# A change to a kernel

A Trainium2 kernel in raw Bass. Each change is traced through the code before it is run; then its result is given, and at the end why.

## The inputs

From the reference program:

~~~python
kernel_name = 'mk_metaformer_d2_conv_nchw384_1a81e6'
~~~

The reference program's inputs, by name, type and shape:

~~~text
x: float32 [4, 384, 32, 32]
L0_conv_x_proj_weight: float32 [4, 44, 384]
L0_conv_dt_projs_weight: float32 [4, 384, 12]
L0_conv_dt_projs_bias: float32 [4, 384]
L0_conv_A_logs: float32 [1536, 16]
L0_conv_Ds: float32 [1536]
L0_conv_ln_weight: float32 [384]
L0_conv_ln_bias: float32 [384]
L0_ffn_c_fc_1: float32 [1536, 32]
L0_ffn_c_fc_2: float32 [1, 12]
L0_ffn_c_proj_1: float32 [32, 1536]
L0_ffn_c_proj_2: float32 [12, 1]
L1_conv_in_proj_w: float32 [1536, 384]
L1_conv_conv_w: float32 [768, 4]
L1_conv_conv_b: float32 [768]
L1_conv_x_proj_w: float32 [56, 768]
L1_conv_dt_proj_w: float32 [768, 24]
L1_conv_dt_proj_b: float32 [768]
L1_conv_A_log: float32 [768, 16]
L1_conv_D: float32 [768]
L1_conv_out_proj_w: float32 [384, 768]
L1_conv_ln_gamma: float32 [384]
L1_conv_ln_beta: float32 [384]
L1_ffn_gate_w: float32 [384, 4]
L1_ffn_gate_b: float32 [4]
L1_ffn_w1: float32 [4, 384, 1536]
L1_ffn_b1: float32 [4, 1536]
L1_ffn_w2: float32 [4, 1536, 384]
L1_ffn_b2: float32 [4, 384]
~~~

## The kernel

This version passes the check below. Parts that the changes do not touch are left out, as marked.

~~~python
from contextlib import ExitStack
import numpy as np
import concourse.bass as bass
import concourse.mybir as mybir
ALU = mybir.AluOpType
ACT = mybir.ActivationFunctionType
AX = mybir.AxisListType
F32 = mybir.dt.float32
F32R = mybir.dt.float32r
BF16 = mybir.dt.bfloat16
EXP_LN, GELU, SILU = "natural_log_exp_and_others", "gelu_and_others", "silu_and_others"
P = 128
# ... lines 13 to 34 left out
SLICES = HT // SLICE
# ... lines 36 to 66 left out
def load_weights(p, m, st, image):
    nc, io = p.nc, p.io
    with nc.Block() as block:
        @block.sync
        def _(eng):
            eng.dma_start(m.ident[:, :], io["ident"]).then_inc(st.small, 16)
# ... lines 73 to 89 left out
        def _(eng):
            eng.memset(m.eps5[:, :], 1e-5).then_inc(st.own, 1)
            eng.memset(m.eps6[:, :], 1e-6).then_inc(st.own, 1)
            eng.wait_ge(st.small, 16 * 6)
            eng.tensor_scalar(m.minus_mean[:, :], m.mean_mat[:, :], -1.0, None, ALU.mult).then_inc(st.own, 1)
            eng.tensor_tensor(m.less_mean[:, :], m.ident[:, :], m.mean_mat[:, :], ALU.subtract).then_inc(st.own, 1)
            for kt in range(CT):
                a = VEC["c2"][0] + kt
                eng.tensor_scalar(m.kin[:, kt, :], m.kmask[:, kt, :], m.vec[:, a:a + 1], None,
                                  ALU.mult).then_inc(st.own, 1)
            eng.tensor_tensor(m.kout[0:2 * RANK, :], m.emask[0:2 * RANK, :], m.c2p[0:2 * RANK, :],
                              ALU.mult).then_inc(st.own, 1)
            eng.wait_ge(st.exped, 2)
            eng.tensor_scalar(m.A0[:, :], m.A0[:, :], -1.0, None, ALU.mult).then_inc(st.own, 1)
            eng.tensor_scalar(m.A1[:, :], m.A1[:, :], -1.0, None, ALU.mult).then_inc(st.own, 1)
            d = m.vec[:, VEC["D0"][0]:VEC["D0"][1]].rearrange("p (k t) -> p t k", t=CT)
            eng.tensor_reduce(m.Dsum[:, :], d, AX.X, ALU.add).then_inc(st.own, 1)
# ... lines 107 to 111 left out
def layer_norm(p, m, st, src, dst, sq, rstd, eps, loaded):
    nc, ps = p.nc, m.ps
    with nc.Block() as block:
# ... lines 115 to 118 left out
        def _(eng):
            for c in range(NH):
                eng.wait_ge(loaded[c], 16)
                for k in range(CT):
                    mm = eng.matmul(ps[:, c, :], m.mean_mat[:, :], src[:, k, cols(c)], start=k == 0, stop=k == CT - 1)
# ... lines 124 to 130 left out
        def _(eng):
            for c in range(NH):
                eng.wait_ge(st.mean, c + 1)
                for k in range(CT):
                    eng.tensor_tensor(dst[:, k, cols(c)], src[:, k, cols(c)], ps[:, c, :],
# ... lines 136 to 153 left out
def lane_scans(p, m, st, directions, lanes, rows, turn=None, load_ahead=None, norms=None):
    nc, ps, low = p.nc, m.ps, m.low
    STEPS = len(lanes) * N
    TILES = len(lanes) // len(directions)
    SLOTS, RING, CRING, BRING, HELD, LEAD, LAG = 2, 4, 4, 3, 4, 2, 3
# ... lines 159 to 177 left out
    def by_pool(s):
        return s % N not in OWN
    tensor_before = [0]
    pool_before = [0]
    for step in range(STEPS):
        tensor_before.append(tensor_before[-1] + by_tensor(step))
        pool_before.append(pool_before[-1] + by_pool(step))
    pool_drives = [step for step in range(STEPS) if not by_tensor(step)]
    def led(s):
        return s - tensor_before[s]
    def pooled(s):
        return pool_before[s]
    def own(s):
        return s - pool_before[s]
    add_order = [a for b in range(STEPS + LAG) for a in ([b - LAG] if b >= LAG and by_pool(b - LAG) else []) +
                 ([b] if b < STEPS and not by_pool(b) else [])]
    place = {a: k + 1 for k, a in enumerate(add_order)}
    own_steps = [step for step in range(STEPS) if not by_pool(step)]
    pool_steps = [step for step in range(STEPS) if by_pool(step)]
    first_add = {step // N: step for step in reversed(add_order)}
    all_added = {step // N: place[step] for step in add_order}
    builds_at, built, before_first = {}, {}, []
    halves = 0
    for d in range(len(directions)):
        begin = d * TILES * N - N + BUILD_AT if d else -2
        for k, n in enumerate(STATES):
            for half in range(2):
                at = begin + 2 * k + half
                (builds_at.setdefault(at, []) if at >= 0 else before_first).append((d, n, half))
                halves += 1
            built[d, n] = halves
    def flat(bank):
        return ps[:, bank:bank + NH, :].rearrange("p c n -> p (c n)")
    def slot(s):
        return flat(2 + 2 * (s % SLOTS))
    def block_of(k):
        return slice(k * P, (k + 1) * P)
    def in_bank(bank, k):
        return ps[:, bank + k // (HALF // P), k % (HALF // P) * P:(k % (HALF // P) + 1) * P]
# ... lines 217 to 246 left out
    def vacated(eng, s):
        if s >= SLOTS:
            old = s - SLOTS
            if by_pool(old):
                eng.wait_ge(st.scanned, old + 1)
            else:
                eng.wait_ge(st.prod, own(old) + 1)
    with nc.Block() as block:
        @block.sync
        def _(eng):
# ... lines 257 to 268 left out
            def load_c(s):
                d = lanes[s // N].direction
                if s >= CRING:
                    old = s - CRING
                    if by_pool(old):
                        eng.wait_ge(st.pooled, pooled(old) + 1)
                    else:
                        eng.wait_ge(st.prod, own(old) + 1)
# ... lines 277 to 283 left out
            def store_norm(j):
                eng.wait_ge(norms.st.normed, j + 1)
                eng.dma_start(norms.to[j // NH][:, :, cols(j % NH)], centred).then_inc(norms.st.stored, 16)
# ... lines 287 to 313 left out
        def _(eng):
# ... lines 315 to 338 left out
            def norm_left(i):
                if ends_norm[i] is not None:
                    eng.wait_ge(norms.st.logged, ends_norm[i] + 1)
                elif centres[i]:
                    eng.wait_ge(norms.st.centred, i // 2 * CT + len(centres[i]))
            def project(i, c):
# ... lines 345 to 349 left out
                for k, src in enumerate(x.kts):
                    mm = eng.matmul(ps[0:BC + x.rank, WORK + c, :], x.wx(k), src[:, cols(c)], start=k == 0,
                                    stop=k == len(x.kts) - 1)
                mm.then_inc(st.projected, 1)
            def turn_b(d):
# ... lines 355 to 357 left out
                for k in range(TT):
                    mm = eng.matmul(ps[:, WORK + 1 if d else 0, k * N:(k + 1) * N], low[0:N, block_of(k)], m.ident[0:N, 0:N],
# ... lines 360 to 374 left out
            def turn_du(i):
# ... lines 376 to 378 left out
                for k in range(TT):
                    mm = eng.matmul(in_bank(WORK, k), m.du[:, i % 2, block_of(k)], m.ident[:, :], start=k % (HALF // P) == 0,
                                    stop=True, is_transpose=True, skip_group_check=True)
                mm.then_inc(st.du_turned, 1)
            def drive(s):
# ... lines 384 to 386 left out
                vacated(eng, s)
                for k in range(TT):
                    mm = eng.matmul(in_bank(2 + 2 * (s % SLOTS), k), m.du_turned[i % 2][:, block_of(k)],
                                    diagonal(n)[:, block_of(k)], start=k % (HALF // P) == 0, stop=True, skip_group_check=True)
                mm.then_inc(st.driven, 1)
            def add(s):
                i = s // N
                if by_pool(s):
                    src = m.held[pooled(s) % HELD]
                    eng.wait_ge(st.pooled, pooled(s) + 1)
                else:
                    src = prod
                    eng.wait_ge(st.prod, own(s) + 1)
# ... lines 400 to 404 left out
                for k in range(TT):
                    mm = eng.matmul(in_bank(0, k), src[:, block_of(k)], m.ident[:, :],
                                    start=s == first_add[i] and k % (HALF // P) == 0, stop=place[s] == all_added[i],
                                    is_transpose=True, skip_group_check=True)
                mm.then_inc(st.summed, 1)
            def back(i):
# ... lines 411 to 417 left out
                for k in range(TT):
                    mm = eng.matmul(in_bank(WORK, k), m.du[:, i % 2, block_of(k)], m.ident[:, :], start=k % (HALF // P) == 0,
# ... lines 420 to 426 left out
            for s in range(STEPS + LAG):
# ... lines 428 to 430 left out
                if s >= LAG and by_pool(s - LAG):
# ... lines 432 to 436 left out
                if not by_pool(s):
# ... lines 438 to 454 left out
        def _(eng):
# ... lines 456 to 488 left out
            def build(d, n, half):
# ... lines 490 to 492 left out
                for k in range(half * TT // 2, (half + 1) * TT // 2):
                    ins = eng.activation(diagonal(n)[:, block_of(k)], m.ident[:, :], ACT.Copy, scale=scales(d, k, n))
# ... lines 495 to 511 left out
            def decay(s):
# ... lines 513 to 515 left out
                to = ring[s % RING]
                if by_tensor(s):
                    if s >= RING:
                        eng.wait_ge(st.scanned, s - RING + 1)
                else:
                    to = slot(s)
                    vacated(eng, s)
                a = lanes[i].a_at + n * CT
                eng.activation(to, m.delta[:, i % 2, :], ACT.Exp, scale=lanes[i].A[:, a:a + 1]).then_inc(st.decay, 1)
            def copy_sum(i):
                eng.wait_ge(st.summed, all_added[i])
# ... lines 527 to 572 left out
        def _(eng):
# ... lines 574 to 577 left out
            def drive(s):
# ... lines 579 to 582 left out
                if s >= RING:
                    eng.wait_ge(st.scanned, s - RING + 1)
                eng.tensor_tensor(ring[s % RING], m.du[:, i % 2, :], m.B[j % BRING], ALU.mult).then_inc(st.dbu, 1)
            def weigh(s):
                h = m.held[pooled(s) % HELD]
                eng.wait_ge(st.c[s % CRING], 16 * (s // CRING + 1))
                eng.wait_ge(st.scanned, s + 1)
                eng.tensor_tensor(h, h, m.C[:, s % CRING, :], ALU.mult).then_inc(st.pooled, 1)
# ... lines 591 to 594 left out
            for s in range(STEPS + 1):
# ... lines 596 to 600 left out
                if s and by_pool(s - 1):
                    weigh(s - 1)
        @block.vector
        def _(eng):
# ... lines 605 to 611 left out
            def scan(s):
                flip = (lambda ap: ap[:, ::-1]) if lanes[s // N].reverse else (lambda ap: ap)
                eng.wait_ge(st.decay, s + 1)
                if by_tensor(s):
                    eng.wait_ge(st.driven, tensor_before[s + 1])
                    decays, drives = ring[s % RING], slot(s)
                else:
                    eng.wait_ge(st.dbu, led(s) + 1)
                    decays, drives = slot(s), ring[s % RING]
                to = slot(s)
                if by_pool(s):
                    if pooled(s) >= HELD:
                        eng.wait_ge(st.summed, place[pool_steps[pooled(s) - HELD]])
                    to = m.held[pooled(s) % HELD]
                eng.tensor_tensor_scan(flip(to), flip(decays), flip(drives), 0.0, ALU.mult, ALU.add).then_inc(st.scanned, 1)
            def weigh(s):
                eng.wait_ge(st.c[s % CRING], 16 * (s // CRING + 1))
                if own(s):
                    eng.wait_ge(st.summed, place[own_steps[own(s) - 1]])
                eng.wait_ge(st.scanned, s + 1)
                eng.tensor_tensor(prod, slot(s), m.C[:, s % CRING, :], ALU.mult).then_inc(st.prod, 1)
            def normalize(i):
                j = ends_norm[i]
                eng.wait_ge(norms.st.rstd, j + 1)
                eng.wait_ge(norms.st.centred, (j + 1) * CT)
                eng.tensor_tensor(centred, centred, over_tiles(rstd), ALU.mult).then_inc(norms.st.normed, 1)
            def take(i):
                eng.wait_ge(st.back, i + 1)
                if lanes[i].after:
                    eng.wait_ge(st.taken, lanes[i].after)
                lanes[i].take(eng, flat(WORK)).then_inc(st.taken, 1)
            delta(0)
            for s in range(STEPS):
                i, n = s // N, s % N
                scan(s)
                if not by_pool(s):
                    weigh(s)
                if ends_norm[i] is not None and n == variance_at(i) + BEHIND + 1:
                    normalize(i)
                if i and n == take_at(i):
                    take(i - 1)
                if n == delta_at(i) and i + 1 < len(lanes):
                    delta(i + 1)
            take(len(lanes) - 1)
def fused_scans(p, m, g, st, moved, directions, tiles, rows, guests, pattern, ending, out, following=None, turn=None, load_ahead=None,
                late=None, gates=None, products=None, inputs=None):
    nc, ps, low = p.nc, m.ps, m.low
    TILES = tiles
    GROUPS = [(d, c) for d, x in enumerate(directions) for c in ((1, 0) if x.reverse else (0, 1))]
# ... lines 661 to 667 stand in the diff
    SKIP_TAKE_AT = 9
    BEHIND, DU_AT = 2, 12
    GATE_AT, PRODUCT_AT, OUT_AT, OUT_COPY_AT = 9, 7, 9, 11
    gated = range(1, TILES + 1) if products is not None else ()
    product_of = {TILES + 2 + f: f for f in range(CT)} if products is not None else {}
    INPUT_AT, INPUT_PLACE_AT, INPUT_TAKE_AT = 7, 9, 11
    input_lanes = sorted(inputs.at) if inputs is not None else []
    input_of = {i: k for k, i in enumerate(input_lanes)}
    input_done = {inputs.at[i]: k + 1 for k, i in enumerate(input_lanes)} if inputs is not None else {}
    TURN_AT, TURN_PLACE_AT, TURN_TAKE_AT = 11, 14, 15
    turned_of = {i: i for i in range(TT)} if late is not None else {}
    PAIR = QUARTER // P
    C_AT = {6: (0,), 8: (1,), 9: (2,), 11: (3,), 13: (4,), 15: (5,)}
    C_LATE = {1: (6,), 3: (7,)}
    PER = HT
    UNITS = len(guests) * E * PER
    HRING, WRING = 4, 2
    def by_pool(s):
        return s % N in POOLED
    LANE_POOL = sum(by_pool(n) for n in range(N))
    pool_steps = [s for s in range(STEPS) if by_pool(s)]
    own_steps = [s for s in range(STEPS) if not by_pool(s)]
    def pooled(s):
        return s // N * LANE_POOL + sum(by_pool(n) for n in range(s % N))
    def own(s):
        return s - pooled(s)
    lane_order = [a for b in range(N + 1) for a in ([b - 1] if b and not by_pool(b - 1) else []) +
                  ([b - BEHIND] if b >= BEHIND and by_pool(b - BEHIND) else [])]
    def added(s):
        return s // N * N + lane_order.index(s % N) + 1
# ... lines 698 to 701 left out
    def kept(s):
        block = TILES * N
        full, at = s // (2 * block), min(s % (2 * block), block)
        both = full * block + at
        theirs = full * TILES * LANE_POOL + pooled(at)
        return both - theirs, theirs
    def last_state(s, src):
        at = 0 if reverse(s) else HALF - 1
        return src[:, at:at + 1]
# ... lines 711 to 719 left out
    held = m.held
    prods = [m.prods[:, b, :] for b in range(PRODS)]
    def pair_at(v, part):
        i = v // len(pattern)
        return i * N + (ending if i == LANES - 1 else pattern)[v % len(pattern)][part]
    PAIRS_IN = UNITS // 2
    ups = {pair_at(v, 0) + k: 2 * v + k for v in range(PAIRS_IN) for k in range(2)}
    gelus = {pair_at(v, 1): v for v in range(PAIRS_IN)}
    downs = {pair_at(v, 2) + k: 2 * v + k for v in range(PAIRS_IN) for k in range(2)}
    evicts = {pair_at(v, 2) + 3: (v + 1) * 2 // PER - 1 for v in range(PAIRS_IN) if (v + 1) * 2 % PER == 0}
    LAST = max([STEPS + 1] + [s + 7 for s in evicts])
    def chunk(k):
        return guests[k // E][0]
    def total(b):
        return ps[:, 5 + b, 0:C]
    def residual(t):
        return g.xt[:, t, :] if t < TT - PAIR else late.xt[:, t - TT + PAIR, :]
    def hidden(u):
        return ps[:, 7, u % 2 * QUARTER:(u % 2 + 1) * QUARTER]
    places = [("projection", 0), ("delta", 0)]
    for step in range(STEPS):
        if fresh(step // N + 2) and step % N == PROJECT_AT:
            places.append(("projection", step // N + 2))
        if step // N + 1 < LANES and step % N == DELTA_AT:
            places.append(("delta", step // N + 1))
        if step // N and step % N == SUM_AT:
            places.append(("sum", step // N - 1))
        if step // N in product_of and step % N == OUT_AT:
            places.append(("out", product_of[step // N]))
        if step // N in input_of and step % N == INPUT_PLACE_AT:
# ... lines 750 to 767 stand in the diff
        before, b = places[place_of[what, k] - SLOTS]
        if before == "projection":
            eng.wait_ge(st.low, b // TILES + 1)
        elif before == "delta":
            eng.wait_ge(st.delta, b + 1)
        elif before == "sum":
            eng.wait_ge(st.taken, b + 1)
        elif before == "out":
            eng.wait_ge(st.out_taken, b + 1)
        elif before == "input":
# ... lines 778 to 785 stand in the diff
                eng.wait_ge(st.kept, kept(b + 1)[0])
    with nc.Block() as block:
        @block.sync
        def _(eng):
            def store_rows(t):
                eng.wait_ge(st.low, t + 1)
                eng.dma_start(rows[t % 2], low[0:BC, :]).then_inc(st.stored, 16)
            def load_b(b):
                s = 2 * b
                t = group(s)
                if b >= BRING:
                    eng.wait_ge(st.dbu, b - BRING + 1)
                if s % N == 0:
                    eng.wait_ge(st.stored, 16 * (t + 1))
                pair = rows[t % 2, s % N:s % N + 2, :].rearrange("(o r) l -> o (r l)", o=1)
                eng.dma_start(m.B[b % BRING], pair.to_broadcast([P, L])).then_inc(st.b[b % BRING], 16)
            def load_c(t, q):
                if t:
                    old = (t * TILES - 1) * N + 2 * q + 2
                    eng.wait_ge(st.prod, own(old))
                    eng.wait_ge(st.pooled, pooled(old))
                eng.wait_ge(st.stored, 16 * (t + 1))
                pair = rows[t % 2, N + 2 * q:N + 2 * q + 2, :].rearrange("(o r) l -> o (r l)", o=1)
                eng.dma_start(m.C[:, 2 * q:2 * q + 2, :].rearrange("p r l -> p (r l)"),
                              pair.to_broadcast([P, L])).then_inc(st.c[q], 16)
            def load_w1(w):
                e, t = w * SLICE // PER % E, w * SLICE % PER
                if w >= WRING:
                    eng.wait_ge(st.hidden, (w - WRING + 1) * SLICE)
                eng.dma_start(g.w1[:, w % WRING, :, :],
                              p.io["w1"][:, e, :, t * P:(t + SLICE) * P]).then_inc(st.w1[w % WRING], 16)
# ... lines 817 to 883 left out
                eng.wait_ge(st.ahead, 16)
            if late is not None:
                eng.wait_ge(moved.sent, 16 * len(guests))
        @block.tensor
        def _(eng):
            def project(i, half):
                x, _, c = lane(i)
                if half == 0 and x.turned:
                    eng.wait_ge(st.turned, TILES)
                if half == 0:
                    vacated(eng, "projection", i)
                    if inputs is not None:
                        eng.wait_ge(st.late_silu, len(inputs.silus))
                for k in range(half * CT, min((half + 1) * CT, len(x.kts))):
                    mm = eng.matmul(bank("projection", i)[0:BC + x.rank, :], x.wx(k), x.kts[k][:, cols(c)], start=k == 0,
                                    stop=k == len(x.kts) - 1, skip_group_check=True)
                    if k == len(x.kts) - 1:
                        mm.then_inc(st.projected, 1)
            def dt_product(i):
                x, j, c = lane(i)
                eng.wait_ge(st.low, i // TILES + 1)
                vacated(eng, "delta", i)
                a = x.dt_at + j * P
                eng.matmul(bank("delta", i), m.lowk[BC:BC + 1 + x.rank, a:a + P], low[BC:BC + 1 + x.rank, :], start=True,
                           stop=True).then_inc(st.dt, 1)
            def add(s):
                i, n = s // N, s % N
                if by_pool(s):
                    src = held[pooled(s) % HELD]
                    eng.wait_ge(st.pooled, pooled(s) + 1)
# ... lines 914 to 924 stand in the diff
                if half == 0:
                    eng.wait_ge(st.ahead, 16)
                    eng.wait_ge(st.gated, TILES)
                    vacated(eng, "out", f)
                for k in range(half * CT, (half + 1) * CT):
                    mm = eng.matmul(bank("out", f), products.w[:, k, f * P:(f + 1) * P], products.z[:, k, cols(0)],
                                    start=k == 0, stop=k == TILES - 1, skip_group_check=True)
                if half:
                    mm.then_inc(st.out, 1)
            def turn_residual(t):
                if t == 0:
                    eng.wait_ge(st.row, 32)
                vacated(eng, "residual", t)
                at = slice(t * P, (t + 1) * P)
                for k in range(CT):
                    eng.matmul(bank("residual", t)[:, k * P:(k + 1) * P], m.x[:, k, at], m.ident[:, :], start=k == 0, stop=False,
                               is_transpose=True, skip_group_check=True)
                eng.matmul(bank("residual", t)[:, 0:C], g.turned[:, at], g.b2[:, :], start=False, stop=True,
                           skip_group_check=True).then_inc(st.x_turned, 1)
            def gate_product(q):
                _, c = inputs.at[input_lanes[q]]
                eng.wait_ge(st.w_input, 16 * (q + 1))
                vacated(eng, "input", q)
                for k in range(CT):
                    mm = eng.matmul(bank("input", q), inputs.w[:, k, :], inputs.u[c][:, k, :], start=k == 0,
                                    stop=k == CT - 1, skip_group_check=True)
                mm.then_inc(st.input, 1)
            def back(i):
                eng.wait_ge(st.copied, i + 1)
                vacated(eng, "sum", i)
                x, j, c = lane(i)
                for k in range(HALF // P):
                    at = slice(k * P, (k + 1) * P)
                    mm = eng.matmul(bank("sum", i)[:, at], m.turned_sum[:, at], m.ident[:, :], start=k == 0,
                                    stop=x.skip is None and k == HALF // P - 1, is_transpose=True, skip_group_check=True)
                if x.skip is not None:
                    eng.wait_ge(st.diagonal, i + 1)
                    mm = eng.matmul(bank("sum", i), m.diagonal[:, :], x.kts[j][:, cols(c)], start=False, stop=True,
# ... lines 963 to 986 left out
            for s in range(LAST):
# ... lines 988 to 990 left out
                if s and s <= STEPS and not by_pool(s - 1):
                    add(s - 1)
                if s < STEPS:
                    if n >= BEHIND and by_pool(s - BEHIND):
# ... lines 995 to 1007 left out
                if s == STEPS:
                    back(LANES - 1)
                if s in ups and n:
                    up(ups[s])
                if s in downs:
                    down(downs[s])
        @block.scalar
        def _(eng):
            eng.preload_act_table_set(EXP_LN)
            def take_projection(i):
                x, _, _ = lane(i)
                eng.wait_ge(st.projected, i // TILES + 1)
                eng.wait_ge(st.dt, i)
                eng.wait_ge(st.stored, 16 * (i // TILES))
                eng.activation(low[0:BC + x.rank, :], bank("projection", i)[0:BC + x.rank, :], ACT.Copy).then_inc(st.low, 1)
            def magnitude(i):
                eng.wait_ge(st.dt, i + 1)
                if i >= 2:
                    eng.wait_ge(st.dbu, (i - 1) * PAIRS)
                eng.activation(m.du[i % 2], bank("delta", i), ACT.Abs).then_inc(st.magnitude, 1)
            def exp_of(i):
                eng.wait_ge(st.magnitude, i + 1)
                eng.activation(m.du[i % 2], m.du[i % 2], ACT.Exp, scale=-1.0).then_inc(st.exped, 1)
            def log_of(i):
                eng.wait_ge(st.exped, i + 1)
                eng.activation(m.du[i % 2], m.du[i % 2], ACT.Ln, bias=1.0).then_inc(st.logged, 1)
            def keep(s):
                eng.wait_ge(st.prod, own(s) + 1)
                eng.activation(carry(s), last_state(s, slot(s)), ACT.Copy).then_inc(st.kept, 1)
            def decay(s):
# ... lines 1038 to 1044 stand in the diff
                eng.wait_ge(st.out, f + 1)
                eng.activation(products.y[:, f, cols(0)], bank("out", f), ACT.Copy).then_inc(st.out_taken, 1)
            def take_residual(t):
                eng.wait_ge(st.x_turned, t + 1)
                eng.activation(residual(t), bank("residual", t)[:, 0:C], ACT.Copy).then_inc(st.x_taken, 1)
            def take_gate(q):
                f, c = inputs.at[input_lanes[q]]
                eng.preload_act_table_set(SILU)
                eng.wait_ge(st.input, q + 1)
                eng.activation(inputs.z[:, f, cols(c)], bank("input", q), ACT.Silu).then_inc(st.input_taken, 1)
                if q == 0:
                    for to, src in inputs.silus:
                        eng.activation(to, src, ACT.Silu).then_inc(st.late_silu, 1)
                eng.preload_act_table_set(EXP_LN)
            def copy_sum(i):
                eng.wait_ge(st.summed, (i + 1) * N)
                if i:
                    eng.wait_ge(st.back, i)
                eng.activation(m.turned_sum, ps[:, 0, :], ACT.Copy).then_inc(st.copied, 1)
            def make_diagonal(i):
                x, j, _ = lane(i)
                if x.skip is not None:
                    if i:
                        eng.wait_ge(st.back, i)
                    eng.activation(m.diagonal[:, :], m.ident[:, :], ACT.Identity, scale=x.skip(j)).then_inc(st.diagonal, 1)
            def take_skipped(i):
                x, j, c = lane(i)
                if x.skip is not None:
                    eng.wait_ge(st.back, i + 1)
                    eng.activation(x.kts[j][:, cols(c)], bank("sum", i), ACT.Copy).then_inc(st.taken, 1)
# ... lines 1075 to 1081 left out
            for s in range(LAST):
                i, n = s // N, s % N
                for b in keeps.get(s, ()):
# ... lines 1085 to 1118 left out
        def _(eng):
# ... lines 1120 to 1126 left out
            def drive(b):
# ... lines 1128 to 1131 left out
                if b >= DRIVES:
                    eng.wait_ge(st.scanned, 2 * (b - DRIVES + 1))
                eng.tensor_tensor(m.dBu[b % DRIVES], over_tiles(m.du[i % 2], 2),
                                  m.B[b % BRING].rearrange("p (r l) -> p r l", r=2), ALU.mult).then_inc(st.dbu, 1)
            def weigh(s):
                h = held[pooled(s) % HELD]
                eng.wait_ge(st.c[s % N // 2], 16 * (group(s) + 1))
                eng.wait_ge(st.scanned, s + 1)
                if first_half(s):
                    eng.tensor_copy(carry(s), last_state(s, h)).then_inc(st.kept_held, 1)
                    eng.wait_ge(st.kept_held, kept(s + 1)[1])
                eng.tensor_tensor(h, h, m.C[:, s % N, :], ALU.mult).then_inc(st.pooled, 1)
            if late is not None:
                rest = slice(L - QUARTER, L)
                eng.tensor_copy(late.un[:, :, :], g.un[:, :, rest]).then_inc(st.aside, 1)
            drive(0)
            for s in range(STEPS):
                i, n = s // N, s % N
                if n == DU_AT and i + 1 < LANES:
                    du(i + 1)
                if n % 2 == 0 and s + 2 < STEPS:
                    drive(s // 2 + 1)
                if n >= BEHIND and by_pool(s - BEHIND):
                    weigh(s - BEHIND)
        @block.vector
        def _(eng):
            def delta(i):
                eng.wait_ge(st.logged, i + 1)
                if i >= 2:
                    eng.wait_ge(st.decay, (i - 1) * N)
                    eng.wait_ge(st.du, i - 1)
                eng.scalar_tensor_tensor(out=m.delta[i % 2], in0=bank("delta", i), scalar=0.0, in1=m.du[i % 2],
                                         op0=ALU.max, op1=ALU.add).then_inc(st.delta, 1)
            def scan(s):
# ... lines 1166 to 1172 stand in the diff
                        eng.wait_ge(st.kept_held, theirs)
# ... lines 1174 to 1184 stand in the diff
                eng.wait_ge(st.c[n // 2], 16 * (group(s) + 1))
                if own(s) >= PRODS:
                    eng.wait_ge(st.summed, added(own_steps[own(s) - PRODS]))
                eng.wait_ge(st.scanned, s + 1)
                eng.tensor_tensor(prods[own(s) % PRODS], slot(s), m.C[:, n, :], ALU.mult).then_inc(st.prod, 1)
            def take(i):
                x, j, c = lane(i)
                if x.skip is not None:
                    return
                eng.wait_ge(st.back, i + 1)
                if i >= TILES:
                    eng.wait_ge(st.taken, i - TILES + 1)
                x.take(eng, j, c, bank("sum", i)).then_inc(st.taken, 1)
            def gate(k):
                eng.wait_ge(st.taken, k + 1)
                if (k, 0) in input_done:
                    eng.wait_ge(st.input_taken, input_done[k, 0])
                eng.tensor_tensor(products.z[:, k, cols(0)], products.z[:, k, cols(0)], products.y[:, k, cols(0)],
                                  ALU.mult).then_inc(st.gated, 1)
            def evict(k):
                e, (here, there) = k % E, guests[k // E]
                eng.wait_ge(st.down, (k + 1) * PER)
                if late is not None and e == 0:
                    eng.wait_ge(st.x_taken, here.stop // P)
                if k:
                    eng.wait_ge(st.evicted, k * PAIR)
                for b in range(PAIR):
                    t, w = here.start // P + b, there.start // P + b
                    eng.scalar_tensor_tensor(out=g.xt[:, t, :], in0=total(b), scalar=g.weights[:, e, w:w + 1],
                                             in1=g.xt[:, t, :], op0=ALU.mult, op1=ALU.add).then_inc(st.evicted, 1)
            for s in range(LAST):
# ... lines 1216 to 1218 left out
                if s and s <= STEPS and not by_pool(s - 1):
# ... lines 1220 to 1231 left out
def to_experts(p, m, st, r_norm, u_norm, w_out, y, z, u, un, following, r, gates, first, done, sent=None):
    nc, ps, vec = p.nc, m.ps, m.vec
# ... lines 1234 to 1239 left out
    def bank(b, q):
        return ps[:, b, 0:PARTS[q].stop - PARTS[q].start]
    with nc.Block() as block:
# ... lines 1243 to 1260 left out
        def _(eng):
            def product(q, f):
                if q > done:
                    eng.wait_ge(st.copied, (q - 1 - done) * CT + f + 1)
                for k in range(DT1):
                    if f == 0:
                        eng.wait_ge(st.gated, (q - done) * DT1 + k + 1)
                    mm = eng.matmul(bank(f, q), w_out[:, k, f * P:(f + 1) * P], z[:, k, PARTS[q]], start=k == 0,
                                    stop=k == DT1 - 1)
                mm.then_inc(st.product, 1)
            def mean(norm, src, b, q):
                if norm is r_norm and q < done:
                    src = y
                elif norm is r_norm:
                    eng.wait_ge(st.copied, (q + 1 - done) * CT)
                else:
                    eng.wait_ge(r_norm.added, (q + 1) * CT)
                if q:
                    eng.wait_ge(norm.centred, q * CT)
                for k in range(CT):
                    mm = eng.matmul(bank(b, q), m.mean_mat[:, :], src[:, k, PARTS[q]], start=k == 0, stop=k == CT - 1)
                mm.then_inc(norm.mean, 1)
            def variance(norm, b, q):
                if q:
                    eng.wait_ge(norm.logged, q)
                for k in range(CT):
                    eng.wait_ge(norm.squared, q * CT + k + 1)
                    mm = eng.matmul(bank(b, q), m.mean_mat[:, :], sq[:, k, PARTS[q]], start=k == 0, stop=k == CT - 1)
# ... lines 1289 to 1328 left out
            eng.matmul(ps[0:E * TT, 2, 0:P], r.comb[:, :, :].rearrange("p e t -> p (e t)"), m.ident[:, :], start=True,
                       stop=True, is_transpose=True).then_inc(st.turned, 1)
        @block.scalar
        def _(eng):
            eng.preload_act_table_set(EXP_LN)
            def copy(q, f):
                eng.wait_ge(st.product, (q - done) * CT + f + 1)
                eng.activation(h[:, f, PARTS[q]], bank(f, q), ACT.Copy).then_inc(st.copied, 1)
# ... lines 1337 to 1340 left out
            def inverse_root(norm, b, q):
# ... lines 1342 to 1344 left out
                eng.activation(rstd[:, PARTS[q]], bank(b, q), ACT.Ln, bias=m.eps5[:, :]).then_inc(norm.logged, 1)
# ... lines 1346 to 1388 left out
            eng.wait_ge(st.step, 3)
# ... lines 1390 to 1400 left out
        def _(eng):
            n = [0]
            def then(ins):
                n[0] += 1
                ins.then_inc(st.step, 1)
                eng.wait_ge(st.step, n[0])
# ... lines 1407 to 1412 left out
            def centre(norm, src, dst, b, q):
                eng.wait_ge(norm.mean, q + 1)
                for k in range(CT):
                    eng.tensor_tensor(dst[:, k, PARTS[q]], src[:, k, PARTS[q]], bank(b, q),
# ... lines 1417 to 1422 left out
            def residual(q):
                eng.wait_ge(r_norm.normed, q + 1)
                eng.wait_ge(st.biased, CT)
                for k in range(CT):
                    w = VEC["gamma"][0] + k
                    eng.scalar_tensor_tensor(out=x[:, k, PARTS[q]], in0=h[:, k, PARTS[q]], scalar=vec[:, w:w + 1],
                                             in1=x[:, k, PARTS[q]], op0=ALU.mult, op1=ALU.add).then_inc(r_norm.added, 1)
# ... lines 1430 to 1484 left out
def between_scans(p, m, st, t, ys, xin, z, moved=None, first=None):
    nc, ps = p.nc, m.ps
# ... lines 1487 to 1489 left out
    UNITS = NH * FT
# ... lines 1491 to 1511 left out
    with nc.Block() as block:
# ... lines 1513 to 1554 left out
        def _(eng):
            def mean(q):
                src, c = norm_of(q)[0], q % NH
                if q // NH == 1:
                    eng.wait_ge(st.added, c + 1)
                if q // NH == 2:
                    eng.wait_ge(st.widened, (c + 1) * CT)
                for k in range(CT):
                    mm = eng.matmul(ps[:, MEAN[q], :], m.mean_mat[:, :], src[:, k, cols(c)], start=k == 0, stop=k == CT - 1)
# ... lines 1564 to 1764 left out
        def _(eng):
            def centre(q):
                (src, dst), c = norm_of(q), q % NH
                eng.wait_ge(st.mean, q + 1)
                for k in range(CT):
                    eng.tensor_tensor(dst[:, k, cols(c)], src[:, k, cols(c)], ps[:, MEAN[q], :],
                                      ALU.subtract).then_inc(st.centred, 1)
            def normalize(q):
                dst, c = norm_of(q)[1], q % NH
                to = normed(c) if q // NH == 2 else dst[:, :, cols(c)]
                eng.wait_ge(st.rstd, q + 1)
                eng.wait_ge(st.centred, (q + 1) * CT)
                eng.tensor_tensor(to, dst[:, :, cols(c)], over_tiles(rstd[:, cols(c)]), ALU.mult).then_inc(st.normed, 1)
            def residual(c):
# ... lines 1779 to 1781 left out
                eng.tensor_tensor(m.x[:, :, cols(c)], m.x[:, :, cols(c)], ys[:, :, cols(c)], ALU.add).then_inc(st.added, 1)
# ... lines 1783 to 1843 left out
def to_last_experts(p, m, g, st, r_norm, u_norm, moe, w_out, y, z, un, done, sent):
    nc, ps, vec = p.nc, m.ps, m.vec
# ... lines 1846 to 1849 left out
    def bank(b, q):
        return ps[:, b, 0:PARTS[q].stop - PARTS[q].start]
    with nc.Block() as block:
# ... lines 1853 to 1859 left out
        def _(eng):
            def product(q, f):
                if q > done:
                    eng.wait_ge(st.copied, (q - 1 - done) * CT + f + 1)
                for k in range(DT1):
                    if f == 0:
                        eng.wait_ge(st.gated, (q - done) * DT1 + k + 1)
                    mm = eng.matmul(bank(f, q), w_out[:, k, f * P:(f + 1) * P], z[:, k, PARTS[q]], start=k == 0,
                                    stop=k == DT1 - 1)
                mm.then_inc(st.product, 1)
            def mean(norm, src, b, q):
                if norm is r_norm and q < done:
                    src = y
                elif norm is r_norm:
                    eng.wait_ge(st.copied, (q + 1 - done) * CT)
                else:
                    eng.wait_ge(r_norm.added, (q + 1) * CT)
                if q:
                    eng.wait_ge(norm.centred, q * CT)
                for k in range(CT):
                    mm = eng.matmul(bank(b, q), m.mean_mat[:, :], src[:, k, PARTS[q]], start=k == 0, stop=k == CT - 1)
                mm.then_inc(norm.mean, 1)
            def variance(norm, b, q):
                if q:
                    eng.wait_ge(norm.logged, q)
                for k in range(CT):
                    eng.wait_ge(norm.squared, q * CT + k + 1)
                    mm = eng.matmul(bank(b, q), m.mean_mat[:, :], sq[:, k, PARTS[q]], start=k == 0, stop=k == CT - 1)
# ... lines 1888 to 1920 left out
        def _(eng):
            eng.preload_act_table_set(EXP_LN)
            def copy(q, f):
                eng.wait_ge(st.product, (q - done) * CT + f + 1)
                eng.activation(h[:, f, PARTS[q]], bank(f, q), ACT.Copy).then_inc(st.copied, 1)
# ... lines 1926 to 1929 left out
            def inverse_root(norm, b, q):
# ... lines 1931 to 1933 left out
                eng.activation(rstd[:, PARTS[q]], bank(b, q), ACT.Ln, bias=m.eps5[:, :]).then_inc(norm.logged, 1)
# ... lines 1935 to 1981 left out
        def _(eng):
# ... lines 1983 to 1986 left out
            def centre(norm, src, dst, b, q):
                eng.wait_ge(norm.mean, q + 1)
                for k in range(CT):
                    eng.tensor_tensor(dst[:, k, PARTS[q]], src[:, k, PARTS[q]], bank(b, q),
# ... lines 1991 to 1996 left out
            def residual(q):
                eng.wait_ge(r_norm.normed, q + 1)
                eng.wait_ge(st.biased, CT)
                for k in range(CT):
                    w = VEC["gamma"][0] + k
                    eng.scalar_tensor_tensor(out=x[:, k, PARTS[q]], in0=h[:, k, PARTS[q]], scalar=vec[:, w:w + 1],
                                             in1=x[:, k, PARTS[q]], op0=ALU.mult, op1=ALU.add).then_inc(r_norm.added, 1)
# ... lines 2004 to 2033 left out
def expert_slice(p, g, st, eng, i):
    e, s, slot = i // SLICES, i % SLICES, i % 2
    w = SLICE * P
    eng.dma_start(g.raw1[:, slot, :, :], p.io["w1"][:, e, :, s * w:(s + 1) * w]).then_inc(st.got[slot], 16)
    eng.dma_start(g.raw2[:, slot, :, :], p.io["w2"][:, e, s * SLICE:(s + 1) * SLICE, :]).then_inc(st.got[slot], 16)
def low_weights(g, st, eng, i):
    slot = i % 2
    eng.wait_ge(st.high, 2 * i + 2)
    eng.wait_ge(st.got[slot], 32 * (i // 2 + 1))
    for raw, hi, lo in ((g.raw1, g.w1_hi, g.w1_lo), (g.raw2, g.w2_hi, g.w2_lo)):
        if i >= 2:
            eng.wait_ge(st.down, (i - 1) * SLICE * NH)
        eng.tensor_tensor(lo[:, slot, :, :], raw[:, slot, :, :], hi[:, slot, :, :].bitcast(F32),
# ... lines 2047 to 2055 left out
def experts(p, m, g, st, image, out):
    nc, ps = p.nc, m.ps
    UNITS = SLICE * NH
    ALL = E * SLICES * UNITS
    RING = 3
    FIRST_ROW = 12
    ROWS = E * NH
    LEAD = 1
# ... lines 2064 to 2066 left out
        eng.matmul(out_ap, w_hi, x_hi, start=start, stop=False, skip_group_check=True)
        eng.matmul(out_ap, w_hi, x_lo, start=False, stop=False, skip_group_check=True)
        return eng.matmul(out_ap, w_lo, x_hi, start=False, stop=stop, skip_group_check=True)
    with nc.Block() as block:
        @block.sync
        def _(eng):
# ... lines 2073 to 2076 left out
            for c in range(NH):
                eng.wait_ge(st.added, (E - 1) * CT * NH + (c + 1) * CT)
# ... lines 2079 to 2084 left out
        def _(eng):
# ... lines 2086 to 2094 left out
            def high(i):
                slot = i % 2
                eng.wait_ge(st.got[slot], 32 * (i // 2 + 1))
                for raw, hi in ((g.raw1, g.w1_hi), (g.raw2, g.w2_hi)):
# ... lines 2099 to 2101 left out
                    eng.activation(hi[:, slot, :, :], raw[:, slot, :, :], ACT.Copy).then_inc(st.high, 1)
            for i in range(E * SLICES):
                for v in range(UNITS):
                    gelu(i, v)
                    if i == 0 and v == 1:
                        eng.wait_ge(st.step, 3)
# ... lines 2108 to 2111 left out
        def _(eng):
            n = [0]
            def then(ins):
                n[0] += 1
                ins.then_inc(st.step, 1)
                eng.wait_ge(st.step, n[0])
# ... lines 2118 to 2146 left out
            def comb_diagonal(r):
# ... lines 2148 to 2150 left out
                for t in range(HALF // P):
                    tile = c * (HALF // P) + t
                    eng.tensor_scalar(g.diag[:, tile, :], m.ident[:, :], g.comb[:, tile, e:e + 1], None,
# ... lines 2154 to 2166 left out
            def weigh(e, c):
                eng.wait_ge(st.down, (e + 1) * SLICES * UNITS - (NH - 1 - c))
                for f in range(CT):
                    b = VEC["b2"][0] + e * CT + f
                    if e:
                        eng.wait_ge(st.added, (e - 1) * CT * NH + c * CT + f + 1)
# ... lines 2173 to 2176 left out
            def accumulate(e, c):
                for f in range(CT):
                    s = e * CT * NH + c * CT + f
                    eng.wait_ge(st.weighed, s + 1)
                    if e:
                        eng.wait_ge(st.added, s - CT * NH + 1)
                    dst = m.x[:, f, cols(c)] if e < E - 1 else g.tmp[:, c * CT + f, :]
                    eng.tensor_tensor(dst, m.x[:, f, cols(c)], g.tmp[:, c * CT + f, :], ALU.add).then_inc(st.added, 1)
# ... lines 2185 to 2209 left out
        def _(eng):
# ... lines 2211 to 2218 left out
            def up(i, v):
                slot, u = i % 2, i * UNITS + v
# ... lines 2221 to 2223 left out
                if u == 1:
                    eng.wait_ge(st.step, 1)
# ... lines 2226 to 2229 left out
                for k in range(CT):
                    w = slice(t * P, (t + 1) * P)
                    mm = passes(eng, ps[:, 6 + u % 2, :], g.w1_hi[:, slot, k, w], g.w1_lo[:, slot, k, w],
                                g.u_hi[:, k, cols(c)], g.u_lo[:, k, cols(c)], k == 0, k == CT - 1)
                mm.then_inc(st.hidden, 1)
            def down(i, v):
                e, s, slot, u = i // SLICES, i % SLICES, i % 2, i * UNITS + v
# ... lines 2237 to 2240 left out
                for f in range(CT):
                    w = slice(f * P, (f + 1) * P)
                    mm = passes(eng, ps[:, 2 * f + c, :], g.w2_hi[:, slot, t, w], g.w2_lo[:, slot, t, w],
# ... lines 2244 to 2259 left out
def build(nc, io, out, rows, half_rows, normed, gates):
    with ExitStack() as ctx:
        p = Program(nc, io)
        banks = ctx.enter_context(nc.psum_tensor("banks", [P, 8, HALF], F32))
        resident = tensors(nc, ctx, [
                ("x", [P, CT, L], F32), ("vec", [P, VEC_N], F32), ("ident", [P, P], F32), ("mean_mat", [P, P], F32),
# ... lines 2266 to 2272 left out
        s_load = stage("load", "small", "alog", "big", "own", "exped")
        ln = ("mean", "centred", "squared", "variance", "logged", "rstd", "normed", "added")
# ... lines 2275 to 2277 left out
        s_scan = stage("scan", "projected", "ones", "low", "stored", "dt", "magnitude", "exped", "logged", "delta", "du",
                       "turned", "kept", "kept_held", "decay", "dbu", "scanned", "prod", "pooled", "summed", "copied",
# ... lines 2280 to 2284 left out
        s_close = stage("close", "gated", "fetched", "product", "copied", "biased", "scores", "step", "exped", "compared",
                        "gates", "turned", "taken")
        s_mid = stage("mid", "mean", "centred", "squared", "variance", "logged", "rstd", "normed", "scaled", "added", "raw", "w_up",
# ... lines 2288 to 2291 left out
        s_moe = stage("moe", "ones", "got0", "got1", "step", "exped", "u_high", "u_split", "high", "split", "hidden", "gelu", "h_high", "h_split", "down",
                      "diag", "rows", "row_taken", "weighed", "added")
# ... lines 2294 to 2302 left out
        with ExitStack() as conv:
# ... lines 2304 to 2315 left out
            def scan_tensors(stack, name):
# ... lines 2317 to 2320 left out
                return Named(m, low=lane[:, 0:2, :].rearrange("p a n -> p (a n)"), ring=[m.h[:, 0, :], m.h[:, 1, :]] + [named["more"][:, k, :] for k in range(2)],
                             held=[m.h[:, 2, :], m.prod[:, 1, :], m.prod[:, 2, :], named["more"][:, 2, :]], prods=m.prod[:, 0, :],
                             B=[m.Bb[:, 0, :], m.Bb[:, 1, :], named["more"][:, 3, :]], du_turned=[m.Cb[:, 0, :], m.Cb[:, 1, :]],
                             b_turned=lane[:, 2, 0:2 * TT * N].rearrange("p (d k) -> p d k", d=2), **named)
            def first_image():
# ... lines 2326 to 2337 left out
                for d, (k, take) in enumerate(order):
                    src = ut if k % 2 else u
                    directions.append(Named(kts=[src[:, t, :] for t in range(CT)],
                                            wx=lambda t, k=k: m.w0x[:, k, t, :], rank=R0, turned=k % 2 == 1))
                    for j in range(CT):
                        lanes.append(Named(direction=d, u=src[:, j, :], A=m.A0, a_at=k * N * CT + j,
                                           dt_at=k * C + j * P, reverse=k >= 2, take=take(j),
                                           after=(d - 1) * CT + j + 1 if d else 0))
                with ExitStack() as scans:
                    norms = Named(st=s_ahead, tile=un, x=[io["x"][i] for i in range(1, B)], to=[normed[i] for i in range(1, B)])
                    lane_scans(p, scan_tensors(scans, "first"), s_scan, directions, lanes, rows, turn=(u, ut), norms=norms)
                p.last = Named(all=s_scan.all + s_ahead.all)
            def half_scan_tensors(stack, name, rows_C=None):
# ... lines 2351 to 2360 left out
                return Named(m, B=[m.Bb[:, 0, :], m.Bb[:, 1, :], m.Cb[:, 0, :]],
                             dBu=[m.h[:, k, :].rearrange("p (r l) -> p r l", r=2) for k in range(2)],
                             held=[m.h[:, 2, cols(0)], m.h[:, 2, cols(1)], named_more],
# ... lines 2364 to 2520 left out
def kernel(**inputs):
# ... lines 2522 to 2544 left out
    arrays = {
        "x": np.concatenate([a["x"], a["x"][:1]]).reshape(B + 1, CT, P, L).transpose(0, 2, 1, 3),
        "ident": np.eye(P, dtype=np.float32),
# ... lines 2548 to 2573 left out
    normed = nc.dram_tensor("normed", (B, P, CT, L), F32, kind="Internal").ap()
# ... lines 2575 to 2581 left out
~~~

## The check

Each version is built for the chip and then run in the instruction-level simulator with its race detector on. The run must end, and the outputs must be finite and agree with the reference within bounds. A version can fail by a data race, a semaphore race, a deadlock, NaN or inf, wrong values, a read of memory that it has not written, or a refusal by the build. The simulator fills memory that was never written with NaN and refuses most reads of bytes that still belong to an earlier tile.

## Change 1, to the kernel above

~~~diff
--- before.py
+++ after.py
@@ -661,7 +661,7 @@
     LANES = len(GROUPS) * TILES
     STEPS = LANES * N
     SLOTS, DRIVES, PRODS, HELD, BRING = 4, 2, 3, 3, 3
-    POOLED = (1, 4, 7, 10, 13)
+    POOLED = (0, 3, 6, 9, 12)
     PAIRS = N // 2
     PROJECT_AT, LOW_AT, STORE_AT = 11, 13, 15
     COPY_AT, BACK_AT, TAKE_AT, SUM_AT, DELTA_AT = 3, 4, 7, 8, 4
@@ -750,18 +750,19 @@
             places.append(("input", input_of[step // N]))
         if step // N in turned_of and step % N == TURN_PLACE_AT:
             places.append(("residual", turned_of[step // N]))
-        places.append(("step", step))
+        if not by_pool(step):
+            places.append(("step", step))
     places.append(("sum", LANES - 1))
     place_of = {what: at for at, what in enumerate(places)}
     def bank(what, k):
         return ps[:, 1 + place_of[what, k] % SLOTS, :]
     def slot(s):
-        return bank("step", s)
+        return held[pooled(s) % HELD] if by_pool(s) else bank("step", s)
     keeps = {}
     for b in own_steps:
         if first_half(b):
             until = place_of["step", b] + SLOTS
-            keeps.setdefault(max(s for s in range(b, b + SLOTS + 1) if place_of["step", s] <= until), []).append(b)
+            keeps.setdefault(max(s for s in own_steps[own(b):own(b) + SLOTS + 1] if place_of["step", s] <= until), []).append(b)
     def vacated(eng, what, k):
         if place_of[what, k] < SLOTS:
             return
@@ -778,8 +779,6 @@
             eng.wait_ge(st.input_taken, b + 1)
         elif before == "residual":
             eng.wait_ge(st.x_taken, b + 1)
-        elif by_pool(b):
-            eng.wait_ge(st.scanned, b + 1)
         else:
             eng.wait_ge(st.prod, own(b) + 1)
             if first_half(b):
@@ -914,11 +913,11 @@
                 else:
                     src = prods[own(s) % PRODS]
                     eng.wait_ge(st.prod, own(s) + 1)
-                if n == 0 and i:
+                if n == lane_order[0] and i:
                     eng.wait_ge(st.copied, i)
                 for k in range(HALF // P):
                     at = slice(k * P, (k + 1) * P)
-                    mm = eng.matmul(ps[:, 0, at], src[:, at], m.ident[:, :], start=n == 0 and k == 0,
+                    mm = eng.matmul(ps[:, 0, at], src[:, at], m.ident[:, :], start=n == lane_order[0] and k == 0,
                                     stop=added(s) == (i + 1) * N, is_transpose=True, skip_group_check=True)
                 mm.then_inc(st.summed, 1)
             def product(f, half):
@@ -1038,7 +1037,10 @@
                 i, n = s // N, s % N
                 if n == 0:
                     eng.wait_ge(st.delta, i + 1)
-                vacated(eng, "step", s)
+                if not by_pool(s):
+                    vacated(eng, "step", s)
+                elif pooled(s) >= HELD:
+                    eng.wait_ge(st.summed, added(pool_steps[pooled(s) - HELD]))
                 x, j, _ = lane(i)
                 eng.activation(slot(s), m.delta[i % 2], ACT.Exp, scale=x.A(j, n)).then_inc(st.decay, 1)
             def copy_out(f):
@@ -1166,7 +1168,7 @@
                 flip = (lambda ap: ap[:, ::-1]) if reverse(s) else (lambda ap: ap)
                 eng.wait_ge(st.decay, s + 1)
                 eng.wait_ge(st.dbu, s // 2 + 1)
-                to, initial = slot(s), 0.0
+                initial = 0.0
                 if not first_half(s):
                     mine, theirs = kept(s - TILES * N + 1)
                     if by_pool(s):
@@ -1174,11 +1176,7 @@
                     else:
                         eng.wait_ge(st.kept, mine)
                     initial = carry(s)
-                if by_pool(s):
-                    if pooled(s) >= HELD:
-                        eng.wait_ge(st.summed, added(pool_steps[pooled(s) - HELD]))
-                    to = held[pooled(s) % HELD]
-                eng.tensor_tensor_scan(flip(to), flip(slot(s)), flip(m.dBu[s // 2 % DRIVES][:, s % 2, :]), initial,
+                eng.tensor_tensor_scan(flip(slot(s)), flip(slot(s)), flip(m.dBu[s // 2 % DRIVES][:, s % 2, :]), initial,
                                        ALU.mult, ALU.add).then_inc(st.scanned, 1)
             def weigh(s):
                 n = s % N
~~~

### Trace

1. The hunks, in order.
 - `POOLED` becomes (0, 3, 6, 9, 12).
 - `places` gets a step entry for own steps only. This alters the rotation of four PSUM banks (1 to 4). `slot(s)` of a pooled step is now `held[...]` in SBUF, and `keeps` chooses among `own_steps`.
 - `vacated` loses its branch on `st.scanned`.
 - `add` moves the `st.copied` wait and the start flag to `lane_order[0]`.
 - `decay` writes `held` after a wait on `st.summed`.
 - `scan` loses that wait and works in place on `slot(s)`.

2. Order of additions, with N = 16 and BEHIND = 2. At b=1 state 0 is pooled, so nothing is added. At b=2 come 1, then 0. The list is 1,0,2,4,3,5,7,6,8,10,9,11,13,12,14,15. It has sixteen entries and 15 is last. The tensor loop issues `add(s - 1)` if own, then `add(s - BEHIND)` if pooled: at n=2 that is 1, 0; at n=5 it is 4, 3; at n=14 it is 13, 12; state 15 comes at the next lane's n=0. The two orders agree, so `added` counts correctly.

3. Does bank 0 still start properly? The first write of a lane is state 1, k=0. It carries the start flag and, for i>0, `eng.wait_ge(st.copied, i)`. State 0 follows on the in-order tensor queue without start. `stop` falls on state 15. Had the flag stayed at n == 0, state 1 would have been lost; `n == lane_order[0]` prevents that.

4. Held slots. Previous users of a held tile are the Exp (Scalar), the scan (Vector), the carry copy and product (Pool), and the transposes (Tensor). `add` waits for `st.pooled`, and decay waits for the `st.summed` of the pooled step three back, so every earlier access is behind it. First trips: steps 0, 3, 6 have pooled 0, 1, 2 and need no wait. Step 9 waits for `added(0)` = 2. In lane 1, step 0 (pooled 5) waits for lane 0 state 6, step 3 for state 9, step 6 for state 12, and step 9 for lane 1 state 0. The last of these needs the add at tensor n=2, which needs `copied` from scalar n=3, before decay(9). No cycle there.

5. Does the scan need its removed wait? It waits `st.decay >= s + 1`. Decay(s) was issued after the `summed` wait and increments on completion, so the ordering carries over. The scan then reads and writes the same elements in the same flipped order, as own steps did in PSUM. Both inputs, `held` and `dBu`, are SBUF tiles over all 128 partitions, so the different-quadrant hang of the Trainium skill's page on VectorE does not apply. ScalarE may write SBUF, and the tile is HALF wide like the bank.

6. New rotation in a full middle lane: 1, 2, D, 4, 5, 7, S, 8, (out or input), 10, (projection), 11, 13, (residual), 14, 15. Decay(5) follows step 1, decay(7) step 2, decay(8) step 4, decay(4) the former lane's 15. Weigh(b) presumably stands behind scan(b+1) on the Vector queue, so a decay must be at least b+2. All of these are. With the projection place, decay(11) follows S or step 8, depending on whether an out/input place is there. Both are behind it.

7. `keeps`: could keep(b) be placed at b+1, ahead of the decay that weigh(b) needs? Window of 7: S, 8, input, 10, giving 10. Of 5: 7, S, 8, input, giving 8. Of 8: 10, 11, 13, or with places 10, P, 11. Of 10: 13. Of 14: 15, 1, 2, D, giving 2. Only an out and an input place in one lane would give 8 for b=7. The out places belong to lanes TILES+2 onward; with TILES = 2·CT = 6 those are lanes 8 to 10, in the second block, where `first_half` is false by `kept`'s arithmetic. Five own candidates cover four places, and keys rise with b, so `kept` counts stay in order.

8. `kept(s)` uses `pooled(at)`. At a whole block of 96 steps it gives 30 pooled and 66 own. `load_c` uses `own(old)` and `pooled(old)`, which follow the new set: q=0 gives states 0 and 1, one of each. These close on the formulas.

9. Non-step places now wait on other predecessors. Input: four back is step 5, kept at scalar 8; the old one was step 6, also kept at 8. Delta: four back is step 14 of the former lane, kept at n=2. Residual without projection or input: 13, 11, 10, 8, so a turn at `TURN_AT` 11 waits for keep(8) at scalar 13. Could scalar work before 13 need a later tensor instruction? The old rotation in the lane with a projection had P, 11, 12, 13, R, so the same turn waited for `st.low`, taken at `LOW_AT` 13. If those constants are issue points, the dependence reached equally far with the same guest pattern, and it ran.

10. Sum place. Old: S-4 was step 4. New: 7, 5, 4, D, so `back(i - 1)` waits `eng.wait_ge(st.delta, b + 1)` for delta(i+1). Can the Vector queue issue that delta before `take(i - 1)` at 7? In the old rotation D was followed by 4, 5, 6, 7, so decay(7) waited for delta(i+1). A passing run therefore had the logarithm before decay(7) and the delta before scan(7). Hence both precede the take, and the Vector side closes.

11. Still on that wait: the tensor queue must hold dt_product(i+1) ahead of back(i-1). Both constants, `BACK_AT` and `DELTA_AT`, are 4, and the loop lines that order them are left out. If back came first, tensor would stop for ever. If dt_product comes first, the chain is dt, magnitude, exp, log, delta. While tensor waits at n=4, adds 1, 0, 2 are issued; weigh(5) needs only `added(1)` and decay(6) only the former lane's 12, so the Vector engine can reach the delta. `places` lists delta before sum, which suggests the helpful order but does not prove it.

12. The last lane has no D: S-4 is step 2, whose product is complete early. In lane 0, places 0 and 1 are the projection and delta, step 1 is place 2, and D is place 4, waiting `st.low` 1. Step 4 is place 5, waiting `st.delta` 1. Fine.

13. Weighing. Data ordering, counts and accumulation flags close. The riskiest new access is ScalarE's Exp into `held`, closed by `eng.wait_ge(st.summed, added(pool_steps[pooled(s) - HELD]))`. The remaining danger is a deadlock from back(i-1) waiting on delta(i+1) in the unseen tensor loop. A pass is the likelier forecast.

Verdict before the run: it passes the check (chance of passing: 73 in 100).

### Result

The version passed the check. It also gave the right result on a Trainium2 chip.

## Why change 1 passed

A near version failed with a data race:

~~~text
PsumBankConflict: PSUM bank conflict (core 0): Activation READ(banks) and the earlier PE WRITE(banks) both use PSUM bank 0, partitions 0-31, and nothing orders them: the earlier instruction is PE instruction #4471 and engine Activation is only synchronized with PE instructions through #4466.
Prior Instruction I-13038 :  PE Matmult out=[dt.float32@banks_set+384:[[4096, 128], [1, 128]]] in=[dt.float32@ident_set:[[128, 128], [1, 128]], dt.float32@prod_set+1408:[[3072, 128], [1, 128]]] start_tensor_calc=False stop_tensor_calc=False is_transpose=True tile_size=(128, 128) tile_position=(0, 0)  update:S[scan_summed]++1
[cut]
~~~

From that version to this one:

~~~diff
--- before.py
+++ after.py
@@ -914,9 +914,9 @@
                     src = prods[own(s) % PRODS]
                     eng.wait_ge(st.prod, own(s) + 1)
-                if n == 0 and i:
+                if n == lane_order[0] and i:
                     eng.wait_ge(st.copied, i)
                 for k in range(HALF // P):
                     at = slice(k * P, (k + 1) * P)
-                    mm = eng.matmul(ps[:, 0, at], src[:, at], m.ident[:, :], start=n == 0 and k == 0,
+                    mm = eng.matmul(ps[:, 0, at], src[:, at], m.ident[:, :], start=n == lane_order[0] and k == 0,
                                     stop=added(s) == (i + 1) * N, is_transpose=True, skip_group_check=True)
                 mm.then_inc(st.summed, 1)
~~~

The change makes state 0 pooled, so `lane_order` begins 1, 0, 2. The first write to bank 0 in each lane is now the transpose of state 1.

Two lines keep this right. `if n == lane_order[0] and i:` holds that transpose behind `copy_sum` of the former lane. `start=n == lane_order[0] and k == 0` restarts the sum there.

The near version tests `n == 0` in both. State 1 then goes out with no `st.copied` wait, while ScalarE may still be reading `ps[:, 0, :]`. Its message reports an Activation READ and a PE WRITE on bank 0, with Activation synchronized only through #4466 and the write at #4471.

The write is to `banks_set+384` (k = 3) from `prod_set+1408` = 1024 + 384. That is the third product buffer if the three lie 512 floats apart, a layout that stands in left-out lines. Lane 1's state 1 then fits: own(17) = 11 and 11 % 3 = 2. The lane is likely, since the message does not print it.

The ordering rule comes from the message and from the Trainium skill's PSUM page, which asks for semaphores by bank and quadrant. By that page's `first_mm` rule, a start on state 0 would also clear the bits after state 1 and drop its term.

The trace in hindsight. The forecast was right. Step 3, resting on step 2's recounted order, decided it: it names both the `st.copied` wait and the start flag. It spells out only the lost state, not the race with `copy_sum` that the near run reports. Step 7's "Of 10: 13" belongs to a lane with projection and residual places; with neither, the formula gives 15. Steps 6, 9, 10 and 11 rested on left-out loop lines. The pass shows no deadlock from `back(i - 1)` waiting on `delta(i+1)`, the doubt carried in steps 11 and 13. The chip result was right as well.

To carry over. When a change reorders the additions into a reused PSUM accumulator, recompute which one is issued first in each group, and check that both the wait for the former group's reader and the start flag sit on that one.
